# A change to a kernel

A Trainium2 kernel in raw Bass. Each change is traced through the code before it is run; then its result is given, and at the end why.

## The inputs

From the reference program:

~~~python
kernel_name = 'mk_vit_tower_cls_d1_tok_img1024_r4_30b0de'
~~~

The reference program's inputs, by name, type and shape:

~~~text
x: float32 [64, 3, 96, 96]
cls_tok: float32 [1, 1, 256]
L0_tok_W_lin: float32 [256, 768]
L0_tok_b_lin: float32 [256]
L0_tok_class_token: float32 [1, 1, 256]
L0_tok_position_embeddings: float32 [1, 37, 256]
L0_attn_W_up: float32 [256, 1024]
L0_attn_conv_w: float32 [4, 512]
L0_attn_conv_b: float32 [512]
L0_attn_Wq: float32 [128, 4, 4]
L0_attn_Wk: float32 [128, 4, 4]
L0_attn_Wv: float32 [128, 4, 4]
L0_attn_W_ig: float32 [1536, 4]
L0_attn_b_ig: float32 [4]
L0_attn_W_fg: float32 [1536, 4]
L0_attn_b_fg: float32 [4]
L0_attn_norm_w: float32 [512]
L0_attn_skip: float32 [512]
L0_attn_W_down: float32 [512, 256]
L0_ffn_gate_w: float32 [256, 32]
L0_ffn_shared_gate_w: float32 [256, 512]
L0_ffn_shared_up_w: float32 [256, 512]
L0_ffn_shared_down_w: float32 [512, 256]
L0_ffn_routed_gate_w: float32 [32, 256, 512]
L0_ffn_routed_up_w: float32 [32, 256, 512]
L0_ffn_routed_down_w: float32 [32, 512, 256]
~~~

## The kernel

This version passes the check below. Parts that the changes do not touch are left out, as marked.

~~~python
from contextlib import ExitStack
from collections import namedtuple
import numpy as np
import concourse.bass as bass
from concourse import mybir
B, C, HW, P = 64, 3, 96, 16
HP = HW // P
N = HP * HP
S = N + 2
F = C * P * P
D = 256
INNER, NH, PH, PD = 512, 4, 128, 4
TAPS = 4
I = 512
E = 32
T = B * S
GS = 8
G = B // GS
GT = GS * S
TS = 3
R = TS * S
NT = -(-GS // TS)
TILES = G * NT
SHORT = GT - (NT - 1) * R
KF, KD, KI = F // 128, D // 128, INNER // 128
SLOT = 128
EXTRA = (T - 1) // (SLOT + 1)
DW = D + 4
WCOLS = 2 * KD * I + KI * D
# ... lines 30 to 36 left out
def height(j):
    return SHORT if j == NT - 1 else R
def columns(j):
    return slice(j * R, j * R + height(j))
PAIRS = [(slice(0, 2), R), (slice(2, NT), SHORT)]
def groups_phase(nc, block, patches, w_lin, pos, cols, w_up, conv, chan, wq, wk, wv, wvt, w_gates, b_gates,
# ... lines 43 to 45 left out
    fb, ab, mb = banks[0:2], banks[2:6], banks[6:8]
    with ExitStack() as ctx:
        def sb(name, shape, dt=f32):
            return ctx.enter_context(nc.sbuf_tensor(name, shape, dt))
        def sem(name):
            return ctx.enter_context(nc.semaphore(name))
# ... lines 52 to 58 left out
        xn = sb("xn", [R, NT, D])
        xn_hi = sb("xn_hi", [128, KD, GT], f32r)
        xn_lo = sb("xn_lo", [128, KD, GT], f32r)
# ... lines 62 to 64 left out
        h_rows = sb("h_rows", [R, 2, NT, D])
# ... lines 66 to 73 left out
        down_w = sort.down_w
        sgu_hi = sb("sgu_hi", [128, KD, 2 * I], f32r)
        sgu_lo = sb("sgu_lo", [128, KD, 2 * I], f32r)
        sd_w = sb("sd_w", [128, KI, D])
# ... lines 78 to 119 left out
        hst = sb("hst", [128, KI, GT])
        att_t = sb("att_t", [128, KD, GT])
        h2 = sb("h2", [R, 2, NT, D])
# ... lines 123 to 125 left out
        xn2 = sb("xn2", [R, NT, D])
        xn2_hi = sb("xn2_hi", [128, KD, GT], f32r)
        xn2_lo = sb("xn2_lo", [128, KD, GT], f32r)
# ... lines 129 to 134 left out
        xs_rows = sb("xs_rows", [R, NT, D])
        silu_g = sb("silu_g", [128, 2, GT])
        act_t = sb("act_t", [128, KI, GT])
        ffn_t = sb("ffn_t", [128, KD, GT])
# ... lines 139 to 156 left out
        v_raw = within(att_t, "p k n -> p (k n)", 0, [KI, 128])
        g_raw = within(att_t, "p k n -> p (k n)", KI * 128, [3, KI, 2 * NH])
        up_t = x_act[:, 1].rearrange("p k n -> p (k n)")[:, 0:KI * D].rearrange("p (k d) -> p k d", k=KI)
# ... lines 160 to 186 left out
        s_q_mm = sem("s_q_mm")
# ... lines 188 to 208 left out
        s_dmat = sem("s_dmat")
        s_cw = sem("s_cw")
        s_md = sem("s_md")
        s_expmd = sem("s_expmd")
        s_norm = sem("s_norm")
        s_nc = sem("s_nc")
        s_ct = sem("s_ct")
        s_pv_mm = sem("s_pv_mm")
        s_sth = sem("s_sth")
        s_mvh = sem("s_mvh")
        s_varh = sem("s_varh")
        s_rstdh = sem("s_rstdh")
        s_sq = sem("s_sq")
        s_last = sem("s_last")
        s_hn = sem("s_hn")
        s_hn_act = sem("s_hn_act")
        s_skip = sem("s_skip")
# ... lines 226 to 233 stand in the diff
        s_mv2 = sem("s_mv2")
        s_ve2 = sem("s_ve2")
        s_rstd2 = sem("s_rstd2")
        s_xn2 = sem("s_xn2")
        s_xn2t_mm = sem("s_xn2t_mm")
        s_xn2t = sem("s_xn2t")
        s_xn2l = sem("s_xn2l")
        s_rt_mm = sem("s_rt_mm")
        s_lgt = sem("s_lgt")
        s_top = sem("s_top")
        s_topi = sem("s_topi")
        s_hot = sem("s_hot")
        s_ts = sem("s_ts")
        s_score = sem("s_score")
        s_xs = sem("s_xs")
        s_xs_out = sort.s_xs_out
        s_rank_mm = sem("s_rank_mm")
        s_own = sem("s_own")
        s_spot = sem("s_spot")
        s_past = sem("s_past")
        s_id = sort.s_id
        s_blank = sem("s_blank")
        s_zone = sem("s_zone")
        s_gu_mm = sem("s_gu_mm")
        s_sg = sem("s_sg")
        s_act = sem("s_act")
        s_sd_mm = sem("s_sd_mm")
        s_ffn = sem("s_ffn")
        s_ft_mm = sem("s_ft_mm")
# ... lines 263 to 268 stand in the diff
            if value > 0:
                eng.wait_ge(semaphore, value)
        def pipeline(eng, step):
            def group(g):
                return Group(g, g % 2) if 0 <= g < G else None
            for n in range(G):
                step(group(n), group(n - 1), group(n - 2), group(n - 3))
        near, next_last, last = (Group(n, n % 2) for n in range(G - 3, G))
        def rank_bank(m):
            return {G - 2: fb[0], G - 1: ab[0]}.get(m.n, mb[1])
        def xn2_banks(m):
            return fb if m.n >= G - 2 else mb
        def by_act(n):
            return (NT - 1) * NH * n
        def by_dve(n):
            return n
        @block.sync
        def _(sp):
            sp.dma_start(lin_w[:], w_lin).then_inc(s_w_emb, 16)
            def load_patches(f):
                wait(sp, s_emb_mm, KD * f.n)
# ... lines 290 to 296 left out
            def clear_zones():
                sp.wait_ge(s_blank, 4)
                for zone, row in [(dram.x_zone, D), (dram.b_zone, DW)]:
# ... lines 300 to 302 left out
            def xs_out(m):
                sp.wait_ge(s_xs, NT * m.n + NT)
                for b, (tiles, rows) in enumerate(PAIRS):
                    at = m.n * GT + 2 * b * R
                    dst = dram.xs[at:at + rows * (tiles.stop - tiles.start), :]
                    sp.dma_start(dst.rearrange("(j p) d -> p j d", p=rows), xs_rows[0:rows, tiles, :]).then_inc(s_xs_out, 16)
            def base_out(m):
                sp.wait_ge(s_base, 2 * m.n + 2)
                for b, (tiles, rows) in enumerate(PAIRS):
                    at = m.n * GT + 2 * b * R
                    dst = dram.base[at:at + rows * (tiles.stop - tiles.start), :]
                    sp.dma_start(dst.rearrange("(j p) d -> p j d", p=rows), base_rows[0:rows, tiles, 0:D]).then_inc(s_base_out, 16)
# ... lines 315 to 326 left out
            def last_rows(which):
                if which == 0:
                    sp.wait_ge(s_h2, 2 * G)
# ... lines 330 to 337 left out
        def _(pool):
# ... lines 339 to 372 left out
            pool.memset(base_rows[:, :, D:], 0.0).then_inc(s_blank, 1)
            pool.wait_ge(s_blank, 3)
            pool.memset(blank[:, D:D + 1].bitcast(mybir.dt.int32), NOWHERE).then_inc(s_blank, 1)
# ... lines 376 to 386 left out
            def rstd_h_of(a, j):
                pool.wait_ge(s_varh, NT * a.n + j + 1)
                n = height(j)
# ... lines 390 to 398 left out
            def number(m):
                wait(pool, s_base_out, 32 * m.n)
                wait(pool, sort.s_b_put, 16 * NT * m.n)
                pool.tensor_copy(base_rows[:, :, D:D + 1].bitcast(mybir.dt.int32),
# ... lines 403 to 422 left out
        def _(act):
# ... lines 424 to 428 left out
            for dst, src in [(down_w[:], w_down), (route_raw, w_route), (sgu_raw[:, 0], w_sgu[:, 0]), (sgu_raw[:, 1], w_sgu[:, 1]),
                             (sd_w[:], w_sd)]:
                act.dma_start(dst, src).then_inc(s_w_ffn, 16)
            def copy(dst, src):
                return act.activation(dst, src, ACT.Copy)
            def split_up():
                act.wait_ge(s_w_front, 3 * 16)
                for z in range(2):
                    half = slice(z * INNER, (z + 1) * INNER)
                    copy(up_hi[:, :, half], up_raw[:, :, half]).then_inc(s_split, 1)
            def split_shared():
                act.wait_ge(s_w_ffn, 5 * 16)
                for c in range(KD):
                    copy(sgu_hi[:, c, :], sgu_raw[:, c]).then_inc(s_split, 1)
                copy(route_w[:, :, 0:E], route_raw).then_inc(s_split, 1)
            def h_rows_of(f):
                for b, (tiles, rows) in enumerate(PAIRS):
                    act.wait_ge(s_h_mm, 2 * f.n + b + 1)
                    dst = h_rows[0:rows, f.p, tiles, :].rearrange("p j d -> p (j d)")
                    copy(dst, fb[b][0:rows, 0:dst.shape[-1]]).then_inc(s_hrows, 1)
            def xn_t_of(f):
                for c in range(KD):
                    act.wait_ge(s_xnt_mm, KD * f.n + c + 1)
                    copy(xn_hi[:, c, :], fb[c][:, 0:GT]).then_inc(s_xnt, 1)
            def xm_of(f, k):
                act.wait_ge(s_up_mm, 2 * KI * f.n + k + 1)
                if k == 0:
                    wait(act, s_xact, KI * f.n)
                act.activation(y[:, k].rearrange("p s t -> p (s t)"), fb[k % 2][:, 0:GT], ACT.Identity,
                               bias=conv_t[:, k, TAPS:TAPS + 1], scale=conv_t[:, k, TAPS - 1:TAPS])
                copy(xm[:, f.p, k].rearrange("p s t -> p (s t)"), fb[k % 2][:, 0:GT]).then_inc(s_xm, 1)
            def silu_z_of(f, k):
                act.wait_ge(s_up_mm, 2 * KI * f.n + KI + k + 1)
                wait(act, s_hst, KI * (f.n - 1))
                if k == 2 and f.n > 0:
                    mixed_gates(f, fb[0])
                act.activation(silu_z[:, f.p, k, :], fb[k % 2][:, 0:GT], ACT.Silu).then_inc(s_sz, 1)
            def mixed_gates(f, bank):
                act.wait_ge(s_gm_mm, f.n + 1)
                wait(act, s_gm, 2 * f.n - 1)
                short = 4 * NH * (NT - 1)
                copy(g_parts[:, 0:short], bank[0:R, GT:GT + short])
                copy(g_parts[0:SHORT, short:], bank[0:SHORT, GT + short:GT + 4 * NH * NT]).then_inc(s_gp, 1)
            def x_act_of(f, pair):
                act.wait_ge(s_conv, CONV * f.n + CONV // 2 * (pair + 1))
                wait(act, s_hst, KI * (f.n - 1))
                for k in (2 * pair, 2 * pair + 1):
# ... lines 476 to 483 stand in the diff
                    act.activation(q_t[:, h, NT - 1, 2 * NH:2 * NH + SHORT], ab[h][:, full:GT], ACT.Copy,
                                   scale=float(INNER // NH) ** -0.5).then_inc(s_q, 1)
            def c_t_of(a, j):
                act.wait_ge(s_c_mm, NT * a.n + j + 1)
                n, w = height(j), height(j) + 2 * NH
# ... lines 489 to 495 stand in the diff
                for h in range(NH):
                    act.activation(hst[:, h, :], x_act[:, a.p, h, :], ACT.Copy,
                                   scale=chan_t[:, h, 1:2]).then_inc(s_skip, 1)
            def v_of(a, j):
                act.wait_ge(s_v_mm, NT * a.n + j + 1)
                n = height(j)
                copy(v[0:n, j, :].rearrange("p (h d) -> p h d", h=NH)[:, :, 0:LAST],
                     ab[j][0:n, :].rearrange("p (h d) -> p h d", h=NH)[:, :, 0:LAST]).then_inc(s_v, 1)
            def log_f(a):
                act.wait_ge(s_fabs, a.n + 1)
                act.activation(fexp[:], fabs[:], ACT.Exp, scale=-1.0).then_inc(s_fexp, 1)
                act.wait_ge(s_fexp, a.n + 1)
                act.activation(fln[:], fexp[:], ACT.Ln, bias=1.0).then_inc(s_fln, 1)
            def decay(a, j):
                n = height(j)
                act.wait_ge(s_b_mm, NT * a.n + j + 1)
                for h in range(NH):
                    g = NH * j + h
                    act.activation(cw[0:n, j, h, 0:n], ab[j][0:n, h * n:(h + 1) * n], ACT.Exp,
                                   bias=a_gate[0:n, g:g + 1]).then_inc(s_dmat, 1)
            def exp_m_d(a):
                act.wait_ge(s_md, a.n + 1)
                act.activation(exp_md[:], m_d[:], ACT.Exp).then_inc(s_expmd, 1)
            def head_norm(a, j):
                n = height(j)
                act.wait_ge(s_rstdh, NT * a.n + j + 1)
# ... lines 522 to 531 stand in the diff
                    copy(xn2_hi[:, c, :], xn2_banks(m)[c][:, 0:GT]).then_inc(s_xn2t, 1)
            def tanh_score(m):
                act.wait_ge(s_top, NT * m.n + NT)
                act.activation(tanh_s[:], top[:, :, 0], ACT.Tanh, scale=0.5).then_inc(s_ts, 1)
            def score_rows(m):
                act.wait_ge(s_score, m.n + 1)
                wait(act, s_xs_out, 32 * m.n)
                wait(act, sort.s_x_put, 16 * NT * m.n)
                for j in range(NT):
                    n = height(j)
                    act.activation(xs_rows[0:n, j, :], xn2[0:n, j, :], ACT.Copy,
                                   scale=score[0:n, j:j + 1]).then_inc(s_xs, 1)
            def silu_g_of(m, k):
                act.wait_ge(s_gu_mm, 2 * KI * m.n + 2 * k + 1)
                wait(act, s_act, KI * m.n + k - 1)
                act.activation(silu_g[:, k % 2, :], mb[0][:, 0:GT], ACT.Silu).then_inc(s_sg, 1)
            def ffn_t_of(m, halves=range(KD)):
                for c in halves:
                    act.wait_ge(s_sd_mm, KD * m.n + c + 1)
                    copy(ffn_t[:, c, :], mb[c][:, 0:GT]).then_inc(s_ffn, 1)
            def step(e, f, a, m):
                if a: q_of(a)
# ... lines 554 to 576 left out
                    exp_m_d(a)
                if m:
                    tanh_score(m)
                    silu_g_of(m, 0)
                    silu_g_of(m, 1)
                if f: silu_z_of(f, 0)
                if f and f.n != 1: x_act_of(f, 0)
                if m: silu_g_of(m, 2)
                if f: silu_z_of(f, 1)
                if m: silu_g_of(m, 3)
                if f and f.n != 1: x_act_of(f, 1)
                if m: score_rows(m)
                if a: head_norm(a, 0)
                if f: silu_z_of(f, 2)
                if a: head_norm(a, 1)
                if f: silu_z_of(f, 3)
                if f and f.n == 1:
# ... lines 594 to 600 stand in the diff
            q_of(a)
            h_rows_of(f)
            c_t_of(a, 0)
            c_t_of(a, 1)
            c_t_of(a, 2)
            v_of(a, 0)
            log_f(a)
            v_of(a, 1)
            xn_t_of(f)
            v_of(a, 2)
            xn2_t_of(m)
            decay(a, 0)
            decay(a, 1)
            xm_of(f, 0)
            decay(a, 2)
            xm_of(f, 1)
            exp_m_d(a)
            tanh_score(m)
            silu_g_of(m, 0)
            skip_of(a)
            xm_of(f, 2)
            head_norm(a, 0)
            xm_of(f, 3)
            silu_g_of(m, 1)
            head_norm(a, 1)
            silu_z_of(f, 0)
            silu_z_of(f, 1)
            silu_z_of(f, 2)
# ... lines 629 to 635 stand in the diff
            ffn_t_of(m, (0,))
            a, m = last, next_last
            q_of(a)
            c_t_of(a, 0)
            c_t_of(a, 1)
            c_t_of(a, 2)
            v_of(a, 0)
            log_f(a)
            v_of(a, 1)
            xn2_t_of(m)
            v_of(a, 2)
            ffn_t_of(near, (1,))
            decay(a, 0)
            decay(a, 1)
            decay(a, 2)
            exp_m_d(a)
            tanh_score(m)
            skip_of(a)
            silu_g_of(m, 0)
            head_norm(a, 0)
            silu_g_of(m, 1)
            head_norm(a, 1)
            silu_g_of(m, 2)
# ... lines 659 to 665 stand in the diff
                xn2_t_of(m)
                split(0, 0)
                tanh_score(m)
                silu_g_of(m, 0)
                score_rows(m)
                silu_g_of(m, 1)
                split(0, 1)
                silu_g_of(m, 2)
                split(1, 0)
                silu_g_of(m, 3)
                split(1, 1)
                ffn_t_of(m)
            sort.last_act = last_group
        @block.vector
        def _(dve):
            dve.wait_ge(s_w_emb, 3 * 16)
            for c in range(KD):
# ... lines 683 to 717 left out
            def mixed_gate_weights():
                dve.wait_ge(s_prep_mm, 5)
                made = mb[1][:, 0:KD * 2 * NH].rearrange("p (c g) -> p c g", c=KD)
                dve.tensor_copy(g_w[:, :, 0:2 * NH], made).then_inc(s_prep, 1)
                dve.wait_ge(s_prep, 21)
                dve.tensor_tensor(g_w[:, :, 2 * NH:], made, g_w[:, :, 0:2 * NH].bitcast(f32),
# ... lines 724 to 743 left out
            def ln1_stats(f):
                for j in range(NT):
                    if j % 2 == 0:
                        dve.wait_ge(s_hrows, 2 * f.n + j // 2 + 1)
                    n = height(j)
                    dve.bn_stats(stats1[0:n, j, :], h_rows[0:n, f.p, j, :]).then_inc(s_st1, 1)
                for j in range(NT):
                    dve.wait_ge(s_st1, NT * f.n + j + 1)
                    n = height(j)
                    dve.bn_aggr(mv1[0:n, j, :], stats1[0:n, j, :]).then_inc(s_mv1, 1)
            def xn_of(f):
                dve.wait_ge(s_rstd1, f.n + 1)
                for j in range(NT):
                    n = height(j)
                    dve.tensor_scalar(xn[0:n, j, :], h_rows[0:n, f.p, j, :], mv1[0:n, j, 0:1], rstd1[0:n, j:j + 1],
                                      ALU.subtract, ALU.mult).then_inc(s_xn, 1)
            def xn_lo_of(f):
                for c in range(KD):
                    dve.wait_ge(s_xnt, KD * f.n + c + 1)
                    dve.tensor_tensor(xn_lo[:, c, :], fb[c][:, 0:GT], xn_hi[:, c, :].bitcast(f32),
# ... lines 764 to 813 left out
            def weigh(a, j):
                dve.wait_ge(s_dmat, NH * (NT * a.n + j + 1))
                n = height(j)
# ... lines 817 to 824 left out
            def norm_2(a, b):
                tiles, rows = PAIRS[b]
# ... lines 827 to 829 left out
                for j in range(NT)[tiles]:
                    dve.wait_ge(s_pv_mm, NT * a.n + j + 1)
                    dve.tensor_copy(norm[0:rows, j, :], ab[j][0:rows, LAST:512:128]).then_inc(s_nc, 1)
                dve.wait_ge(s_nc, NT * a.n + tiles.stop)
                these, squared = norm[0:rows, tiles], norm2[0:rows, tiles]
                dve.scalar_tensor_tensor(these, these, -1.0, these, ALU.mult, ALU.max).then_inc(s_norm, 1)
                dve.wait_ge(s_norm, done + 1)
                dve.tensor_tensor(these, these, exp_md[0:rows, tiles], ALU.max).then_inc(s_norm, 1)
# ... lines 838 to 842 left out
            def head_stats(a, j):
                n = height(j)
# ... lines 845 to 850 left out
            def head_var(a, j):
                n = height(j)
# ... lines 853 to 860 left out
            def last_channel(a, j):
                n = height(j)
                dve.wait_ge(s_rstdh, NT * a.n + j + 1)
                dve.scalar_tensor_tensor(o[0:n, j, :, LAST], mv_h[0:n, j, :, 0], -float(LAST), rstd_h[0:n, j, :],
                                         ALU.mult, ALU.mult).then_inc(s_last, 1)
            def head_norm(a, j):
                n = height(j)
                dve.wait_ge(s_rstdh, NT * a.n + j + 1)
                dve.tensor_tensor(o[0:n, j, :, 0:LAST],
                                  ab[j][0:n, :].rearrange("p (h d) -> p h d", h=NH)[:, :, 0:LAST],
                                  rstd_h[0:n, j, :].unsqueeze(2).broadcast_to([n, NH, LAST]),
                                  ALU.mult).then_inc(s_hn, 1)
            def state(a):
                dve.wait_ge(s_skip, NH * a.n + NH)
                for h in range(NH):
                    if h == 0:
                        dve.wait_ge(s_hnt_mm, a.n + 1)
                    dve.scalar_tensor_tensor(hst[:, h, :], ab[h][:, 0:GT], chan_t[:, h, 0:1], hst[:, h, :],
                                             ALU.mult, ALU.add).then_inc(s_hmix, 1)
# ... lines 880 to 902 stand in the diff
                dve.wait_ge(s_rstd2, m.n + 1)
                for j in range(NT):
                    n = height(j)
                    dve.tensor_scalar(xn2[0:n, j, :], h2[0:n, m.p, j, :], mv2[0:n, j, 0:1], rstd2[0:n, j:j + 1],
                                      ALU.subtract, ALU.mult).then_inc(s_xn2, 1)
            def xn2_lo_of(m):
                for c in range(KD):
                    dve.wait_ge(s_xn2t, KD * m.n + c + 1)
                    dve.tensor_tensor(xn2_lo[:, c, :], xn2_banks(m)[c][:, 0:GT], xn2_hi[:, c, :].bitcast(f32),
                                      ALU.subtract).then_inc(s_xn2l, 1)
            def route(m):
                dve.wait_ge(s_rt_mm, m.n + 1)
                for tiles, rows in PAIRS:
                    made = xn2_banks(m)[0][0:rows, 2 * E * tiles.start:2 * E * tiles.stop]
                    dve.tensor_reduce(logits[0:rows, tiles], made.rearrange("p (j u e) -> p j e u", u=2, e=E), AX.X,
                                      ALU.add).then_inc(s_lgt, 1)
            def choose(m):
                dve.wait_ge(s_lgt, 2 * m.n + 2)
                for j in range(NT):
                    n = height(j)
                    dve.max(top[0:n, j, :], logits[0:n, j, :]).then_inc(s_top, 1)
                for j in range(NT):
                    dve.wait_ge(s_top, NT * m.n + j + 1)
                    n = height(j)
# ... lines 927 to 930 left out
                for j in range(NT):
                    n = height(j)
# ... lines 933 to 937 left out
            def rank_of(m):
                seq = sort.in_order(dve)
                tiles = slice(NT * m.n, NT * m.n + NT)
                dve.wait_ge(s_rank_mm, m.n + 1)
                dve.tensor_tensor(own[:], rank_bank(m)[0:R, 0:NT * E].rearrange("p (j e) -> p j e", e=E),
                                  hot[:, tiles, :], ALU.mult).then_inc(s_own, 1)
                dve.wait_ge(s_own, m.n + 1)
                seq(dve.tensor_reduce(rank[:, tiles], own[:], AX.X, ALU.add))
                seq(dve.tensor_scalar(late[:], rank[:, tiles], SLOT - 0.5, float(NOWHERE), ALU.is_gt, ALU.mult))
                seq(dve.scalar_tensor_tensor(spot_f[:], top_f[:], float(SLOT), rank[:, tiles], ALU.mult, ALU.add))
                dve.tensor_tensor(sort.spot[:, tiles], spot_f[:], late[:], ALU.add).then_inc(s_spot, 1)
            def past_of(m):
                seq = sort.in_order(dve)
                tiles = slice(NT * m.n, NT * m.n + NT)
                seq(dve.tensor_reduce(chosen[:], hot[:, tiles, :].rearrange("p j e -> p e j"), AX.X, ALU.add))
                dve.tensor_tensor(sort.past[:], sort.past[:], chosen[:], ALU.add).then_inc(s_past, 1)
            def expert_act(m, k):
# ... lines 955 to 958 left out
                dve.tensor_tensor(act_t[:, k, :], silu_g[:, k % 2, :], mb[1][:, 0:GT], ALU.mult).then_inc(s_act, 1)
            def base_of(m):
                wait(dve, s_base_out, 32 * m.n)
                wait(dve, sort.s_b_put, 16 * NT * m.n)
                for b, (tiles, rows) in enumerate(PAIRS):
                    dve.wait_ge(s_ft_mm, 2 * m.n + b + 1)
                    made = mb[b][0:rows, 0:(tiles.stop - tiles.start) * D].rearrange("p (j d) -> p j d", d=D)
                    dve.tensor_tensor(base_rows[0:rows, tiles, 0:D], made, h2[0:rows, m.p, tiles, :],
# ... lines 967 to 1091 left out
            norm_2(a, 0)
            head_stats(a, 0)
            head_var(a, 0)
            head_stats(a, 1)
            head_var(a, 1)
            expert_act(m, 0)
            score_of(m)
            norm_2(a, 1)
            head_stats(a, 2)
            head_var(a, 2)
            expert_act(m, 1)
            last_channel(a, 0)
            expert_act(m, 2)
            last_channel(a, 1)
            head_norm(a, 2)
            last_channel(a, 2)
            expert_act(m, 3)
# ... lines 1109 to 1115 stand in the diff
                ln2_stats(m)
                base_of(next_last)
                xn2_of(m)
                xn2_lo_of(m)
                route(m)
                choose(m)
                score_of(m)
                rank_of(m)
                expert_act(m, 0)
                past_of(m)
                split(0, 0)
                expert_act(m, 1)
                split(0, 1)
                expert_act(m, 2)
                split(1, 0)
                expert_act(m, 3)
                split(1, 1)
# ... lines 1133 to 1138 left out
        def _(pe):
# ... lines 1140 to 1153 left out
            def turn_up():
                pe.wait_ge(s_prep, 13)
                for k in range(KI):
                    for c in range(KD):
                        at = (k % 2) * D + c * 128
# ... lines 1159 to 1170 left out
            def stream(bank, moving, times):
                for _ in range(times):
                    pe.matmul(bank[:, :], ident[:], moving[:, 0:2, :].rearrange("p k d -> p (k d)"),
                              start=True, stop=True)
            def embed(f, c):
                if c == 0:
                    pe.wait_ge(s_patch, 16 * f.n + 16)
                wait(pe, s_sz, KI * f.n - 1 + c)
# ... lines 1179 to 1182 left out
            def to_rows(dst, src, done):
                for b, (tiles, rows) in enumerate(PAIRS):
                    for j in range(NT)[tiles]:
                        for c in range(KD):
                            last = pe.transpose(dst[b][0:rows, (j % 2) * D + c * 128:(j % 2) * D + (c + 1) * 128],
                                                src[:, c, columns(j)], ident[:])
                    last.then_inc(done, 1)
            def h_rows_of(f):
# ... lines 1191 to 1193 left out
                to_rows(fb, h_t[:].rearrange("p c s t -> p c (s t)"), s_h_mm)
            def to_columns(dst, src, ready, n, done):
                for c in range(KD):
                    for j in range(NT):
                        if c == 0:
                            pe.wait_ge(ready, NT * n + j + 1)
                        rows = height(j)
                        last = pe.transpose(dst[c][:, columns(j)], src[0:rows, j, c * 128:(c + 1) * 128],
                                            ident[0:rows, 0:rows])
# ... lines 1203 to 1207 left out
                        last = pe.matmul(dst, weights[w][:, c, at:at + 128], x[part][:, c, :],
                                         start=(n == 0), stop=(n == 3 * KD - 1))
                        n += 1
                return last
            def up(f, k):
                if f.n == 0:
                    pe.wait_ge(s_prep, 7 if k < KI else 8)
                if k < 2:
                    pe.wait_ge(s_xnl, KD * f.n + KD)
                elif k < 2 + KI:
                    pe.wait_ge(s_xm, KI * f.n + k - 1)
                else:
                    pe.wait_ge(s_sz, KI * f.n + k - KI - 1)
                split_product(fb[k % 2][:, 0:GT], (up_hi, up_lo), (xn_hi, xn_lo), k * 128).then_inc(s_up_mm, 1)
            def q_of(a, heads_at):
                pe.wait_ge(s_xact, KI * a.n + KI)
                if a.n == 0:
# ... lines 1225 to 1233 stand in the diff
                return xm[:, a.p, h, TS * j:TS * j + height(j) // S, :].rearrange("p s t -> p (s t)")
            def v_of(a, j):
                if a.n == 0:
                    pe.wait_ge(s_prep, 18)
                pe.wait_ge(s_ct, NT * a.n + j + 1)
                for h in range(NH):
                    last = pe.matmul(ab[j][0:height(j), h * 128:(h + 1) * 128], xm_tile(a, h, j), v_w[:, h],
                                     start=True, stop=True)
                last.then_inc(s_v_mm, 1)
            def mixed_gates(f):
                if f.n == 0:
                    bank = mb[0]
                    pe.wait_ge(s_prep, 22)
                else:
                    bank = fb[0]
                    pe.wait_ge(s_sz, KI * f.n + 1)
                for j in range(NT):
                    tile = columns(j)
                    dst = bank[0:height(j), GT + 16 * j:GT + 16 * (j + 1)]
# ... lines 1253 to 1258 left out
            def scores(a, j):
                n, w = height(j), height(j) + 2 * NH
                if j == 0:
                    pe.wait_ge(s_q, NH * a.n + NH)
                for h in range(NH):
                    last = pe.matmul(ab[j][0:n, h * w:(h + 1) * w], x_act[:, a.p, h, columns(j)],
# ... lines 1265 to 1277 left out
            def decay(a, j):
                if j == 0:
                    pe.wait_ge(s_parts, 2 * a.n + 2)
                n = height(j)
# ... lines 1282 to 1288 left out
            def heads(a, j):
                n = height(j)
                pe.wait_ge(s_cw, NT * a.n + j + 1)
                for h in range(NH):
                    last = pe.matmul(ab[j][0:n, h * 128:(h + 1) * 128], cw[0:n, j, h, 0:n],
                                     v[0:n, j, h * 128:(h + 1) * 128], start=True, stop=True)
                last.then_inc(s_pv_mm, 1)
            def heads_t(a):
                pe.wait_ge(s_hn_act, by_act(a.n + 1))
                pe.wait_ge(s_hn, by_dve(a.n + 1))
                pe.wait_ge(s_last, NT * (a.n + 1))
                for j in range(NT):
                    for h in range(NH):
                        n = height(j)
                        last = pe.transpose(ab[h][:, columns(j)], o[0:n, j, h, :], ident[0:n, 0:n])
                last.then_inc(s_hnt_mm, 1)
            def down(a):
                if a.n == 0:
                    pe.wait_ge(s_w_ffn, 5 * 16)
                for k in range(KI):
# ... lines 1309 to 1322 stand in the diff
                    pe.wait_ge(s_prep, 25)
                for j in range(NT):
                    tile, n = columns(j), height(j)
                    for c in range(KD):
                        pe.matmul(xn2_banks(m)[0][0:n, 2 * j * E:2 * (j + 1) * E], xn2_hi[:, c, tile], route_w[:, c],
                                  start=(c == 0), stop=False)
                    for c in range(KD):
                        last = pe.matmul(xn2_banks(m)[0][0:n, 2 * j * E:(2 * j + 1) * E], xn2_lo[:, c, tile],
                                         route_w[:, c, 0:E], start=False, stop=(c == KD - 1))
                last.then_inc(s_rt_mm, 1)
            def ranks(m):
                pe.wait_ge(s_hot, NT * m.n + NT)
                pe.wait_ge(sort.s_const2, 7)
                wait(pe, s_past, m.n)
                if m.n < G - 2:
                    pe.wait_ge(s_act, KI * m.n + 2)
# ... lines 1339 to 1347 left out
            def gate_up(m, k):
# ... lines 1349 to 1353 left out
                    pe.wait_ge(s_sg, KI * m.n + k)
                for u in range(2):
                    if u and k:
                        pe.wait_ge(s_act, KI * m.n + k)
                    if u and k == 2 and m.n < G - 2:
                        pe.wait_ge(s_own, m.n + 1)
                    at = u * I + k * 128
                    split_product(mb[u][:, 0:GT], (sgu_hi, sgu_lo), (xn2_hi, xn2_lo), at).then_inc(s_gu_mm, 1)
            def shared_down(m, halves=range(KD)):
                pe.wait_ge(s_act, KI * m.n + KI)
                for c in halves:
                    for k in range(KI):
                        last = pe.matmul(mb[c][:, 0:GT], sd_w[:, k, c * 128:(c + 1) * 128], act_t[:, k, :],
                                         start=(k == 0), stop=(k == KI - 1))
                    last.then_inc(s_sd_mm, 1)
            def ffn_rows(m):
# ... lines 1370 to 1376 stand in the diff
                    scores(a, 1)
                    scores(a, 2)
                    if a.n == 0: mixed_gates(a)
                    v_of(a, 0)
                    v_of(a, 1)
                if f and f.n == 0: stream(ab[3], lin_w, 4)
                if f: to_columns(fb, xn, s_xn, f.n, s_xnt_mm)
                if a: v_of(a, 2)
                if m: to_columns(mb, xn2, s_xn2, m.n, s_xn2t_mm)
                if f: up(f, 0)
                if a: f_sums(a)
                if f:
                    up(f, 1)
                    up(f, 2)
                if a: gates_t(a)
                if f: up(f, 3)
# ... lines 1393 to 1409 left out
                if m: gate_up(m, 1)
                if f:
                    if f.n > 0: mixed_gates(f)
                    up(f, 6)
                if m:
                    ranks(m)
                    gate_up(m, 2)
                if m: gate_up(m, 3)
                if f: up(f, 7)
                if m: shared_down(m)
                if e: embed(e, 0)
                if m: ffn_rows(m)
                if a: heads_t(a)
                if e: embed(e, 1)
                if f and f.n == 0:
                    turn_up()
# ... lines 1426 to 1436 stand in the diff
            scores(a, 2)
            v_of(a, 0)
            v_of(a, 1)
            to_columns(fb, xn, s_xn, f.n, s_xnt_mm)
            v_of(a, 2)
            to_columns(mb, xn2, s_xn2, m.n, s_xn2t_mm)
            f_sums(a)
            gates_t(a)
            up(f, 0)
            tops_t(a)
            decay(a, 0)
            decay(a, 1)
            decay(a, 2)
            route(m)
            up(f, 1)
            heads(a, 0)
            heads(a, 1)
            gate_up(m, 0)
            heads(a, 2)
            up(f, 2)
            up(f, 3)
            gate_up(m, 1)
            up(f, 4)
            up(f, 5)
            mixed_gates(f)
            up(f, 6)
            ranks(m)
            heads_t(a)
            up(f, 7)
# ... lines 1466 to 1475 stand in the diff
            v_of(a, 0)
            shared_down(near, (1,))
            v_of(a, 1)
            to_columns(fb, xn2, s_xn2, m.n, s_xn2t_mm)
            v_of(a, 2)
            f_sums(a)
            gates_t(a)
            ffn_rows(near)
            tops_t(a)
            decay(a, 0)
            decay(a, 1)
            route(m)
            decay(a, 2)
            stream(fb[1], sd_w, 1)
            heads(a, 0)
            heads(a, 1)
            gate_up(m, 0)
            heads(a, 2)
            gate_up(m, 1)
            ranks(m)
            gate_up(m, 2)
            gate_up(m, 3)
# ... lines 1498 to 1510 stand in the diff
            gate_up(m, 1)
            pe.wait_ge(s_past, G)
            sort.count(pe)
            gate_up(m, 2)
            gate_up(m, 3)
            shared_down(m)
            sort.slot_table(pe)
            ffn_rows(m)
class Sort:
    def __init__(self, ctx, nc, dram, banks):
        f32, i32, u32, bf16 = (mybir.dt.float32, mybir.dt.int32, mybir.dt.uint32, mybir.dt.bfloat16)
        self.dram, self.banks = dram, banks
        self.steps = 0
        def sb(name, shape, dt=f32):
            return ctx.enter_context(nc.sbuf_tensor(name, shape, dt))
        def sem(name):
            return ctx.enter_context(nc.semaphore(name))
        self.ident = sb("ident", [128, 128])
        self.x_act = sb("x_act", [128, 2, KI, GT])
        self.silu_z = sb("silu_z", [128, 2, KI, GT])
        self.down_w = sb("down_w", [128, KI, D])
        self.lin_w = sb("lin_w", [128, KF, D])
        assert KD * I <= KI * GT and KF >= KI
        self.wts = [b[:].rearrange("p a k t -> p (a k t)")[:, 0:2 * KD * I] for b in (self.x_act, self.silu_z)]
        self.wts_down = [w[:, 0:KI, :].rearrange("p k d -> p (k d)") for w in (self.down_w, self.lin_w)]
# ... lines 1536 to 1543 left out
        self.before = sb("before", [R, R], bf16)
# ... lines 1545 to 1597 left out
    def scatter(self, pool, zone, rows, j, t, done):
        n = height(j)
        pool.indirect_dma_start(zone, bass.IndirectOffsetOnAxis(ap=self.spot[0:n, t:t + 1], axis=0),
                                rows[0:n, j, :], None, bounds_check=E * SLOT - 1, oob_is_err=False).then_inc(done, 16)
# ... lines 1602 to 1606 left out
    def constants(self, pool):
# ... lines 1608 to 1615 left out
        for dst, pattern, base, cm in [(self.levels, [[SLOT, EXTRA]], SLOT, 0), (self.iota_p, [[1, 1]], 0, 1),
                                       (self.token, [[GT, G], [R, NT]], 0, 1)]:
# ... lines 1618 to 1654 left out
def experts_phase(nc, block, w_exp, out, dram, sort, banks):
# ... lines 1656 to 1659 left out
    with ExitStack() as ctx:
        def sb(name, shape, dt=f32):
            return ctx.enter_context(nc.sbuf_tensor(name, shape, dt))
        def sem(name):
            return ctx.enter_context(nc.semaphore(name))
        wts23 = sb("wts23", [128, 2, 2 * KD * I])
        wts_down23 = sb("wts_down23", [128, 2, KI * D])
        wts = sort.wts + [wts23[:, i, :] for i in range(2)]
        wts_down = sort.wts_down + [wts_down23[:, i, :] for i in range(2)]
        xg = sb("xg", [128, 4, D])
# ... lines 1670 to 1677 left out
        rows = sb("rows", [128, 4, D])
# ... lines 1679 to 1699 left out
        def wait(eng, semaphore, value):
            if value > 0:
                eng.wait_ge(semaphore, value)
# ... lines 1703 to 1729 left out
        def _(sp):
            def load_x(k):
                wait(sp, s_xgt_mm, k - 3)
# ... lines 1733 to 1736 left out
            def load_gate_up(k, load, n):
                wait(sp, s_w_lo, 2 * (k - 4) + 2)
                load(sp, w_exp, n, wts[k % 4], 0, s_wts[k % 4])
            def load_down(k, load, n):
                wait(sp, s_y_mm, k - 3)
# ... lines 1742 to 1779 left out
        def _(pool):
            def list_late(t):
                n = height(t % NT)
# ... lines 1783 to 1786 left out
            def scatter(k, rows_at):
                pool.wait_ge(s_y, k + 1)
                pool.indirect_dma_start(out, bass.IndirectOffsetOnAxis(ap=rows_at, axis=0),
                                        rows[:, k % 4, :], None, bounds_check=T - 1,
# ... lines 1791 to 1798 left out
            def gather_late_base(k):
# ... lines 1800 to 1803 left out
                gather(dram.base, bg[:, k % 4, 0:D], k - E, s_base_late[k % 4])
# ... lines 1805 to 1815 left out
            for k in range(E):
# ... lines 1817 to 1835 left out
                scatter(k, bg[:, k % 4, D:D + 1].bitcast(u32))
# ... lines 1837 to 1848 left out
        def _(dve):
            def rows_of(k):
# ... lines 1851 to 1853 left out
                dve.scalar_tensor_tensor(rows[:, k % 4, :], banks[6 + k % 2][:, 0:D], 1.0, bg[:, k % 4, 0:D],
# ... lines 1855 to 1859 left out
            def x_lo_of(k):
                e = k % 2
                dve.wait_ge(s_xgt, k + 1)
                dve.tensor_tensor(x_lo[:, e, :], banks[0][:, e * D:(e + 1) * D], x_hi[:, e, :].bitcast(f32),
# ... lines 1864 to 1894 left out
        def _(act):
            def x_of(k):
                e = k % 2
                act.wait_ge(s_xgt_mm, k + 1)
                act.activation(x_hi[:, e, :], banks[0][:, e * D:(e + 1) * D], ACT.Copy).then_inc(s_xgt, 1)
# ... lines 1900 to 1908 left out
            def turn(k, extra):
# ... lines 1910 to 1926 left out
                wait(act, s_ae, k - 1)
# ... lines 1928 to 1932 left out
        def _(pe):
            def x_of(k):
                fetched(pe, k, s_x_in, s_x_late)
                wait(pe, s_x_lo, k - 1)
                for c in range(KD):
                    last = pe.transpose(banks[0][:, (k % 2) * D + c * 128:(k % 2) * D + (c + 1) * 128],
# ... lines 1939 to 1956 left out
            def down(k):
# ... lines 1958 to 1961 left out
                wait(pe, s_y, k - 1)
                for c in range(KI):
                    last = pe.matmul(banks[6 + k % 2][:, 0:D], act_et[:, k % 2, c, :],
                                     wts_down[k % 4][:, c * D:(c + 1) * D], start=(c == 0), stop=(c == KI - 1))
# ... lines 1966 to 1985 left out
def vit_tower(nc, patches, w_lin, pos, cols, w_up, conv, chan, wq, wk, wv, wvt, w_gates, b_gates,
              w_down, w_route, w_sgu, w_sd, w_exp, out):
    f32, i32 = mybir.dt.float32, mybir.dt.int32
    dram = Dram(nc.dram_tensor("xs_rows_dram", (T, D), f32).ap(),
                nc.dram_tensor("base_rows_dram", (T, D), f32).ap(),
                nc.dram_tensor("x_zone_dram", (E * SLOT, D), f32).ap(),
# ... lines 1992 to 2008 left out
def kernel(**inputs):
# ... lines 2010 to 2016 left out
    laid = {
# ... lines 2018 to 2034 left out
        "w_exp": np.concatenate(
            [a[L + "ffn_routed_gate_w"].reshape(E, KD, 128, I).transpose(0, 2, 1, 3).reshape(E, 128, KD * I),
             a[L + "ffn_routed_up_w"].reshape(E, KD, 128, I).transpose(0, 2, 1, 3).reshape(E, 128, KD * I),
             a[L + "ffn_routed_down_w"].reshape(E, KI, 128, D).transpose(0, 2, 1, 3).reshape(E, 128, KI * D)], 2),
# ... lines 2039 to 2043 left out
    out = nc.dram_tensor("out", (T, D), mybir.dt.float32, kind="ExternalOutput").ap()
    vit_tower(nc, *args, out)
    r = run_bass_kernel_spmd(nc, [laid], core_ids=[0])
    return r.results[0]["out"].reshape(B, S, D)
~~~

## The check

Each version is built for the chip and then run in the instruction-level simulator with its race detector on. The run must end, and the outputs must be finite and agree with the reference within bounds. A version can fail by a data race, a semaphore race, a deadlock, NaN or inf, wrong values, a read of memory that it has not written, or a refusal by the build. The simulator fills memory that was never written with NaN and refuses most reads of bytes that still belong to an earlier tile. The race detector takes semaphore waits and drains, with what follows from them, as order. Queue order serves between TensorE's matmuls and transposes, except in the row-tile case below; on another engine it does not order a compute instruction's write after an earlier compute instruction's read, whatever the distance. It also counts as data races, when nothing orders them, two engines on one PSUM bank and 32-partition quadrant, reads included; two matmuls from different row tiles of one tiling mode into one bank and quadrant; and two Pool instructions in which different Q7 cores both read or both write the same 16 partitions, the cores being counted from each operand's start partition. A wait on an engine's compute instruction covers its earlier compute instructions. Most reads of SBUF or PSUM bytes last written under another tensor's name are refused, padding included.

## Change 1, to the kernel above

~~~diff
--- before.py
+++ after.py
@@ -226,8 +226,6 @@
         s_hnt_mm = sem("s_hnt_mm")
         s_hmix = sem("s_hmix")
         s_hst = sem("s_hst")
-        s_wd_mm = sem("s_wd_mm")
-        s_att = sem("s_att")
         s_at_mm = sem("s_at_mm")
         s_h2 = sem("s_h2")
         s_st2 = sem("s_st2")
@@ -263,6 +261,8 @@
         s_base = sort.s_base
         s_base_out = sort.s_base_out
         sort.borrow(cw, o)
+        ORDER = (2, 0, 1)
+        TURN = (2, 3, 1, 0)
         CONV = KI * (TAPS - 1)
         CONSTS = 12 + 2 * TS
         def wait(eng, semaphore, value):
@@ -476,8 +476,8 @@
                     act.activation(x_act[:, f.p, k, :], y[:, k].rearrange("p s t -> p (s t)"),
                                    ACT.Silu).then_inc(s_xact, 1)
             def q_of(a):
-                for h in range(NH):
-                    act.wait_ge(s_q_mm, NH * a.n + h + 1)
+                for i, h in enumerate(TURN):
+                    act.wait_ge(s_q_mm, NH * a.n + i + 1)
                     full = (NT - 1) * R
                     act.activation(q_t[:, h, 0:NT - 1, 2 * NH:], ab[h][:, 0:full].rearrange("p (j t) -> p j t", t=R),
                                    ACT.Copy, scale=float(INNER // NH) ** -0.5)
@@ -489,7 +489,7 @@
                 copy(c_t[0:n, j, :, 0:w],
                      ab[j][0:n, 0:NH * w].rearrange("p (h t) -> p h t", h=NH)).then_inc(s_ct, 1)
             def skip_of(a):
-                wait(act, s_wd_mm, KD * a.n)
+                wait(act, s_at_mm, 2 * a.n)
                 if a.n == 0:
                     act.wait_ge(s_prep, 18)
                 act.wait_ge(s_xact, KI * a.n + KI)
@@ -522,10 +522,6 @@
                 for h in range(NH):
                     act.activation(o[0:n, j, h, 0:LAST], ab[j][0:n, h * 128:h * 128 + LAST], ACT.Copy,
                                    scale=rstd_h[0:n, j, h:h + 1]).then_inc(s_hn_act, 1)
-            def att_t_of(a, halves=range(KD)):
-                for c in halves:
-                    act.wait_ge(s_wd_mm, KD * a.n + c + 1)
-                    copy(att_t[:, c, :], ab[c][:, 0:GT]).then_inc(s_att, 1)
             def xn2_t_of(m):
                 for c in range(KD):
                     act.wait_ge(s_xn2t_mm, KD * m.n + c + 1)
@@ -594,7 +590,6 @@
                     x_act_of(f, 0)
                     x_act_of(f, 1)
                 if m: ffn_t_of(m)
-                if a: att_t_of(a)
                 if f and f.n == 1: split_shared()
             pipeline(act, step)
             f, a, m = last, next_last, near
@@ -629,7 +624,6 @@
             silu_z_of(f, 3)
             silu_g_of(m, 2)
             score_rows(m)
-            att_t_of(a)
             silu_g_of(m, 3)
             x_act_of(f, 0)
             x_act_of(f, 1)
@@ -659,7 +653,6 @@
             silu_g_of(m, 3)
             score_rows(m)
             ffn_t_of(m, (0,))
-            att_t_of(a, (0,))
             ffn_t_of(m, (1,))
             def last_group(split):
                 m = last
@@ -880,23 +873,21 @@
                     dve.wait_ge(s_hmix, NH * a.n + h + 1)
                     dve.tensor_tensor(hst[:, h, :], hst[:, h, :], silu_z[:, a.p, h, :],
                                       ALU.mult).then_inc(s_hst, 1)
-            def att_t_of(a, c):
-                dve.wait_ge(s_wd_mm, KD * a.n + c + 1)
-                dve.tensor_copy(att_t[:, c, :], ab[c][:, 0:GT]).then_inc(s_att, 1)
             def h2_of(a):
-                for b, (tiles, rows) in enumerate(PAIRS):
-                    dve.wait_ge(s_at_mm, 2 * a.n + b + 1)
-                    made = ab[2 + b][0:rows, 0:(tiles.stop - tiles.start) * D].rearrange("p (j d) -> p j d", d=D)
+                for b in (1, 0):
+                    tiles, rows = PAIRS[b]
+                    dve.wait_ge(s_at_mm, 2 * a.n + 2 - b)
+                    made = ab[b][0:rows, 0:(tiles.stop - tiles.start) * D].rearrange("p (j d) -> p j d", d=D)
                     dve.tensor_tensor(h2[0:rows, a.p, tiles, :], made, h_rows[0:rows, a.p, tiles, :],
                                       ALU.add).then_inc(s_h2, 1)
             def ln2_stats(m):
-                for j in range(NT):
-                    if j % 2 == 0:
-                        dve.wait_ge(s_h2, 2 * m.n + j // 2 + 1)
+                for i, j in enumerate(ORDER):
+                    if i < 2:
+                        dve.wait_ge(s_h2, 2 * m.n + i + 1)
                     n = height(j)
                     dve.bn_stats(stats2[0:n, j, :], h2[0:n, m.p, j, :]).then_inc(s_st2, 1)
-                for j in range(NT):
-                    dve.wait_ge(s_st2, NT * m.n + j + 1)
+                for i, j in enumerate(ORDER):
+                    dve.wait_ge(s_st2, NT * m.n + i + 1)
                     n = height(j)
                     dve.bn_aggr(mv2[0:n, j, :], stats2[0:n, j, :]).then_inc(s_mv2, 1)
             def xn2_of(m):
@@ -1109,7 +1100,6 @@
             rank_of(m)
             state(a)
             past_of(m)
-            att_t_of(a, 1)
             h2_of(a)
             def last_group(split):
                 m = last
@@ -1225,9 +1215,7 @@
                     pe.wait_ge(s_prep, 12)
                 for h in heads_at:
                     if h < 2:
-                        wait(pe, s_att, KD * (a.n - 1) + h + 1)
-                    else:
-                        wait(pe, s_h2, 2 * a.n)
+                        wait(pe, s_h2, 2 * a.n - h)
                     pe.matmul(ab[h][:, 0:GT], score_w[:, h], x_act[:, a.p, h, :],
                               start=True, stop=True).then_inc(s_q_mm, 1)
             def xm_tile(a, h, j):
@@ -1309,14 +1297,14 @@
                     pe.wait_ge(s_hst, KI * a.n + k + 1)
                     if k == 0:
                         pe.wait_ge(s_hmix, KI * a.n + KD)
-                    for c in range(KD):
-                        last = pe.matmul(ab[c][:, 0:GT], down_w[:, k, c * 128:(c + 1) * 128], hst[:, k, :],
+                    for b, j in ((0, 0), (1, 2)):
+                        last = pe.matmul(ab[b][0:height(j), 0:D], hst[:, k, columns(j)], down_w[:, k, :],
                                          start=(k == 0), stop=(k == KI - 1))
-                        if k == KI - 1:
-                            last.then_inc(s_wd_mm, 1)
-            def att_rows(a):
-                pe.wait_ge(s_att, KD * a.n + KD)
-                to_rows(ab[2:4], att_t, s_at_mm)
+                last.then_inc(s_at_mm, 1)
+                for k in range(KI):
+                    last = pe.matmul(ab[0][0:R, D:2 * D], hst[:, k, columns(1)], down_w[:, k, :],
+                                     start=(k == 0), stop=(k == KI - 1))
+                last.then_inc(s_at_mm, 1)
             def route(m):
                 pe.wait_ge(s_xn2l, KD * m.n + KD)
                 if m.n == 0:
@@ -1370,7 +1358,7 @@
                 pe.wait_ge(s_ffn, KD * m.n + KD)
                 to_rows(mb, ffn_t, s_ft_mm)
             def step(e, f, a, m):
-                if a: q_of(a, range(1, NH))
+                if a: q_of(a, (1, 0))
                 if f: h_rows_of(f)
                 if a:
                     scores(a, 0)
@@ -1426,11 +1414,10 @@
                     stream(ab[3], lin_w, 1)
                     mixed_gate_weights()
                 if a: down(a)
-                if f: q_of(f, range(0, 1))
-                if a: att_rows(a)
+                if f: q_of(f, (2, 3))
             pipeline(pe, step)
             f, a, m = last, next_last, near
-            q_of(a, range(1, NH))
+            q_of(a, (1, 0))
             h_rows_of(f)
             scores(a, 0)
             scores(a, 1)
@@ -1466,10 +1453,9 @@
             gate_up(m, 2)
             down(a)
             gate_up(m, 3)
-            att_rows(a)
             shared_down(m, (0,))
             a, m = last, next_last
-            q_of(a, range(NH))
+            q_of(a, TURN)
             scores(a, 0)
             scores(a, 1)
             scores(a, 2)
@@ -1498,13 +1484,12 @@
             heads_t(a)
             shared_down(m, (0,))
             down(a)
-            att_rows(a)
             shared_down(m, (1,))
             ffn_rows(m)
             m = last
-            stream(ab[1], sd_w, 1)
+            stream(ab[2], sd_w, 1)
             to_columns(fb, xn2, s_xn2, m.n, s_xn2t_mm)
-            stream(ab[1], sd_w, 1)
+            stream(ab[2], sd_w, 1)
             route(m)
             gate_up(m, 0)
             ranks(m)
~~~

### Trace

1. The hunks, in order:
   - `s_wd_mm` and `s_att` go. `ORDER = (2, 0, 1)` and `TURN = (2, 3, 1, 0)` arrive.
   - ACT `q_of` reads `ab[h]` in TURN order, waiting on `s_q_mm` by position.
   - `skip_of` waits on `s_at_mm, 2 * a.n`.
   - ACT `att_t_of` and its three calls go.
   - DVE `att_t_of` goes. `h2_of` reads `ab[1]`, then `ab[0]`. `ln2_stats` follows ORDER.
   - PE `q_of` waits on `s_h2` for heads 0 and 1 only.
   - PE `down` writes token rows into `ab[0]` and `ab[1]`. `att_rows` goes.
   - PE calls become `(1, 0)`, `(2, 3)` and `TURN`. Two `stream` calls move from `ab[1]` to `ab[2]`.

2. Sizes: HP=6, N=36, S=38, GT=304, R=114, NT=3, SHORT=76, KD=2, KI=4, G=8. PAIRS are tiles 0..1 with 114 rows and tile 2 with 76 rows.

3. `down` operands. The stationary operand is `hst[:, k, columns(j)]`, [128,114] or [128,76]. The moving operand is `down_w[:, k, :]`, [128,256]. The output is `ab[b][0:height(j), 0:D]`, 1 KiB of one 2 KiB bank. It sums over channels and gives token rows by D, which is what `h2` needs without a transpose. Both operands are declared f32 (`hst` by `sb`, `down_w` from Sort's `sb`), and the old product used the same pair swapped. Legal, and the same mathematics.

4. Do interleaved groups damage each other's written bits? Tile 0 is in `ab[0]` and tile 2 in `ab[1]`, so their `start` flags clear different banks. Tile 1 then starts in `ab[0]` columns 256..511, after tile 0 has taken its k=3. The Trainium skill's PSUM page says a first matmul clears bits over the bank, not data. Tile 0 is finished and never accumulates again, so its data survives.

5. Are `ab[0]` and `ab[1]` free when `down` starts? `state` reads `ab[0]` and `ab[1]` in its first two `s_hmix` instructions. `down` at k=0 waits for `s_hmix` at 4n+2 and `s_hst` at 4n+1. The bank readers are finished. Each k waits for `s_hst` at 4n+k+1. The tile 1 loop has no waits of its own, but it runs after the k=3 wait on the same queue, so all four `hst` slices are ready.

6. `s_at_mm` counts. The first increment rides the k=3, b=1 matmul, and the earlier tile 0 matmul is covered by it. The second rides tile 1's last. For group 0 the values are 1 and 2, for group 3 they are 7 and 8, for group 7 they are 15 and 16. `h2_of` takes b=1 with wait 2n+1, then b=0 with wait 2n+2. b=1 reads `ab[1]` while PE may write `ab[0]`: different banks. b=0 reads `ab[0]` after both of its halves.

7. `made` shapes. b=1: `ab[1][0:76, 0:256]` seen as one j, into `h2[0:76, p, 2:3]`. b=0: `ab[0][0:114, 0:512]` seen as two, tile 0 low and tile 1 high, matching `D:2 * D` for `columns(1)`. The placement agrees.

8. `ln2_stats`. Tile 2 waits for `s_h2` at 2m+1, which is the b=1 sum. Tile 0 waits for 2m+2, the b=0 sum, which also holds tile 1. The second loop waits for `s_st2` at 3m+i+1 for tile ORDER[i], in the order of the increments. Every aggregate reads its own statistics. `s_mv2` now counts 2, 0, 1. Its consumer is left out; a per-tile or per-pair wait there would matter, but `xn2_of` waits on a single `s_rstd2` per group. Nothing printed shows a partial wait.

9. `s_q_mm` order. PE issues `(2, 3)` at the end of a step and `(1, 0)` at the start of the next. For a=0 the values are 1, 2, 3, 4 for heads 2, 3, 1, 0, and ACT waits for i+1 in that order. Group 6 gets `(2, 3)` in pipeline step 7 and `(1, 0)` in the first tail; group 7 gets TURN in the second. No head is missed or doubled.

10. Heads 2 and 3 have lost their `s_h2` wait. Who read `ab[2]` and `ab[3]` last? No longer `h2_of`, but `state` for the previous group. `down` waited for all of its `s_hst` on PE's own queue before `q_of(f, (2, 3))`, and DVE's `hmix` instructions come before those increments. For group 0 there is no prior group; the old code had no positive wait for any head there either, and `s_prep, 12` is taken in both calls. This closes.

11. Heads 1 and 0. Head 1 waits for `s_h2` at 2n-1, the `ab[1]` read of the previous group; head 0 waits for 2n, the `ab[0]` read. For n=0 both are skipped; for n=7 they are 13 and 14. Reversing the heads matches the reversed sums. `scores(a, 0)` overwrites `ab[0]` only after `s_q` 4n+4.

12. Waits removed from ACT. Does `h_rows_of(f)` still follow `h2_of(f-2)`, which reads the same `h_rows` parity? ACT runs `q_of(a)` first with a=f-1; its last wait is head 0's matmul, which waited for `s_h2` at 2a. Closed. `ffn_t` rewrites wait for `s_sd_mm`, issued after the earlier `ffn_rows`. `q_t` rewrites wait for the next `s_q_mm`, after the earlier `scores`. `x_act_of` and `silu_z_of` keep their `s_hst` waits.

13. `skip_of` rewrites `hst` after `s_at_mm` 2n, every `down` matmul of group n-1 including tile 1's. `down_w`'s later reuse: `last_rows` shows `s_h2, 2 * G`, reached only after `s_at_mm` 16. Its other lines are left out.

14. DVE writes `h2[a.p]` after `base_of(a-2)` read it on the same queue. The order comes from DVE's own waits on `s_hmix` in `state(a)`, which cover its earlier compute instructions, and through PE as well: `mb` must be released before the transposes or `gate_up` of the next group, and `down(a)` follows those in every section. Where the transposes go to `mb`, the releasing wait is the printed one on `s_xn2` in `to_columns`; where they go to `fb` instead, it is in omitted lines. No printed line of that release is changed.

15. Waits removed from PE. `shared_down` still waits for `s_act`. `embed` still waits for `s_sz`. `ffn_rows` still waits for `s_ffn`. None of these leaned on `s_att`.

16. `stream(ab[2], ...)` in the last section: `ab[2]` was last read by `state(last)`, and `down(last)` waited for it. The old target `ab[1]` could now still be read by `h2_of(last)`, and it is no longer used. `ranks(last)` writes `ab[0]` after transposes that wait for `s_xn2`, which follow `h2_of`. Sort's later banks are not printed, but its PE work comes after both streams in queue order.

17. Deadlock? `h2_of` now needs only `down(a)`, which PE issues before `q_of(f, (2, 3))`; the next `(1, 0)` needs `h2_of`. No cycle, and fewer edges than before. `att_t` keeps its aliases `v_raw` and `g_raw`, and no printed line reads `att_t` itself afterwards.

18. Weighing: no printed line gives a fault. The riskiest new access is head 2 and 3's unguarded write to `ab[2]` and `ab[3]`, closed by `pe.wait_ge(s_hst, KI * a.n + k + 1)` in `down`. The residual risk is the omitted consumer of `s_mv2`, which would be a data race if it waits by tile. The forecast is a pass.

Verdict before the run: it passes the check (chance of passing: 84 in 100).

### Result

The version passed the check. It also gave the right result on a Trainium2 chip.

## Why change 1 passed

A near version failed with a data race:

~~~text
PsumBankConflict: PSUM bank conflict (core 0): PE WRITE(bank3) and the earlier DVE READ(bank3) both use PSUM bank 3, partitions 0-31, and nothing orders them: the earlier instruction is DVE instruction #1073 and engine PE is only synchronized with DVE instructions through #1070.
Prior Instruction I-3475 : DVE TensorTensor wait:S[s_at_mm]>=15 out=[dt.float32@h2_set+1280:[[1536, 76], [1, 256]]] in=[dt.float32@bank3_set:[[512, 76], [1, 256]], dt.float32@h_rows_set+1280:[[1536, 76], [1, 256]]] op=AluOpType.add  update:S[s_h2]++1
[cut]
~~~

From that version to this one:

~~~diff
--- before.py
+++ after.py
@@ -1488,7 +1488,7 @@
             ffn_rows(m)
             m = last
-            stream(ab[1], sd_w, 1)
+            stream(ab[2], sd_w, 1)
             to_columns(fb, xn2, s_xn2, m.n, s_xn2t_mm)
-            stream(ab[1], sd_w, 1)
+            stream(ab[2], sd_w, 1)
             route(m)
             gate_up(m, 0)
~~~

The easiest place to break is the first `stream` after `m = last`. `h2_of` now reads `ab[0]` and `ab[1]` instead of `ab[2]` and `ab[3]`, and `att_rows(a)` is gone. Since `ab = banks[2:6]`, `ab[1]` is bank 3.

The near version streamed into `ab[1]`. Its message names DVE #1073, waiting for `s_at_mm` >= 15, reading 76 partitions of bank3 and adding `h_rows`. That is `h2_of(last)` with b=1, since 2*7+2-1 = 15. PE was synchronized only through #1070. PE's queue order puts the stream after `down(a)`, but it says nothing about DVE's later read of that product. That the PE write is the first stream is likely, as the message prints only the DVE instruction. Before the second stream, `to_columns` waits on `s_xn2`, which DVE raises after `h2_of`.

This version uses `stream(ab[2], sd_w, 1)`, bank 4. Its last reader is the h=2 product of `state(last)`, which precedes that head's `s_hst` increment. `pe.wait_ge(s_hst, KI * a.n + k + 1)` in `down(last)` reaches 31 at k=2 and 32 at k=3, so that read is finished. The deciding rule, two engines on one bank and quadrant needing an order, comes from the message and the PSUM skill page.

The trace in hindsight. The forecast was right. Step 16 decided it: it named the last reader of `ab[2]`, the wait in `down(last)` that covers it, and that `ab[1]` "could now still be read by `h2_of(last)`", which is the near version's failure. Step 18 ranked the unguarded `q_of` writes of heads 2 and 3 as riskier; the same `s_hst` wait closes those. Steps 8, 13 and 14 leaned on left-out lines: the consumer of `s_mv2`, the reuse of `down_w`, and, where the transposes go to `fb`, the release of `mb` before the next `h2` write. The pass shows that none of them fails in the simulator; the correct chip result is separate evidence.

To carry over. When a change moves an engine's reads to other PSUM banks, recheck every other writer of the new banks, filler matmuls included, for a wait that covers the new read; the wait before the producing matmul does not cover it.
